# LSTM neighbour aggregation, then edge-conditioned message passing with layer normalisation

A Trainium2 kernel in raw Bass, and a series of changes to it. Each change is traced through the code, then its result is given.

The first block runs an LSTM over 17 steps and 13 node chunks: Pool gathers rows, PE transposes and multiplies, ACT applies the gates and DVE updates `cell` and `hidden`, with counting semaphores guarding each ring of slots. A second block adds a linear projection to `x1`, normalises it and writes the projected rows to `table`. The edge loop handles 104 groups of eight 128-edge tiles: a three-layer edge network on PE and ACT gives weights, DVE forms messages and one-hot selections, and PE sums them into a window of receivers that DVE adds to `acc`. If some edge misses its 80-wide window, the loop runs 79 rounds, shifting `dst` and turning `acc` by 80 each time. A last block multiplies `acc` by `w_out`, adds the residual, normalises and stores.

## The inputs

The reference program's inputs, by name, type and shape:

~~~text
x: float32 [6250, 128]
src: int32 [106250]
dst: int32 [106250]
edge_attr_4: float32 [106250, 4]
edge_attr_8: float32 [106250, 8]
L0_gnn_w_ih: float32 [512, 128]
L0_gnn_w_hh: float32 [512, 128]
L0_gnn_b_ih: float32 [512]
L0_gnn_b_hh: float32 [512]
L0_gnn_w_lin: float32 [128, 128]
L0_gnn_b_lin: float32 [128]
L1_gnn_W_up_s: float32 [32, 32]
L1_gnn_W_up_v: float32 [32, 32]
L1_gnn_A1: float32 [8, 64]
L1_gnn_b1: float32 [64]
L1_gnn_A2: float32 [64, 64]
L1_gnn_b2: float32 [64]
L1_gnn_A3: float32 [64, 128]
L1_gnn_W_out_s: float32 [64, 32]
L1_gnn_W_out_v: float32 [64, 32]
~~~

## The kernel

This version passes the check below.

~~~python
from contextlib import ExitStack
import numpy as np
import concourse.bass as bass
from concourse import mybir
F32 = mybir.dt.float32
I32 = mybir.dt.int32
BF16 = mybir.dt.bfloat16
ALU = mybir.AluOpType
ACT = mybir.ActivationFunctionType
P = 128
NODES, DIM, HID = 6250, 128, 128
EDGES = 106250
STEPS = EDGES // NODES
MUL = 32
NODE_TILES = -(-NODES // P)
NODE_COLS = NODE_TILES * P
LAST_ROWS = NODES - (NODE_TILES - 1) * P
CHUNK = 512
CHUNKS = [(c, min(CHUNK, NODE_COLS - c)) for c in range(0, NODE_COLS, CHUNK)]
NCH = len(CHUNKS)
WORK = [(t, c) for t in range(STEPS) for c in range(NCH)]
GATES = (0, 2, 1, 3)
GROUP = 8
HALF = GROUP // 2
SUPER = 64
EDGE_TILES = -(-(-(-EDGES // P)) // SUPER) * SUPER
NGROUP = EDGE_TILES // GROUP
WIN = 80
ROUNDS = -(-NODES // WIN)
TURN = ROUNDS * WIN
FAR = 1 << 24
PAIR = (4, 6, 7)
def window_bases():
    centre = (np.arange(EDGE_TILES) + 0.5) * P * NODES / EDGES
    base = np.clip(np.rint(centre - WIN / 2), 0, None).astype(int)
    width = max(base[g * GROUP + GROUP - 1] - base[g * GROUP] for g in range(NGROUP)) + WIN
    width += width % 2
    base = np.minimum(base, TURN - width)
    return base, width
BASE, GWIDTH = window_bases()
def build(nc, t):
    ctx = ExitStack()
    with ctx:
        def sb(name, shape, dt=F32, scope=ctx):
            return scope.enter_context(nc.sbuf_tensor(name, shape, dt))
        def ps(name, shape, dt=F32, scope=ctx):
            return scope.enter_context(nc.psum_tensor(name, shape, dt))
        def sem(name):
            return ctx.enter_context(nc.semaphore(name))
        x1 = sb("x1", [P, NODE_TILES, DIM])
        dst = sb("dst", [P, EDGE_TILES])
        rel = sb("rel", [P, EDGE_TILES])
        base_row = sb("base_row", [P, EDGE_TILES])
        src_index = sb("src_index", [P, EDGE_TILES], I32)
        attr = sb("attr", [P, 4, EDGE_TILES])
        node_iota = sb("node_iota", [P, WIN])
        ones = sb("ones", [P, P])
        ident = sb("ident", [P, P])
        eps = sb("eps", [P, 1])
        w_up = sb("w_up", [P, P])
        a1 = sb("a1", [P, GROUP * P])
        a2 = sb("a2", [P, P])
        a3 = sb("a3", [P, P])
        b12 = sb("b12", [P, 2])
        w_out = sb("w_out", [P, 3 * P])
        w_lin = sb("w_lin", [P, P])
        b_lin = sb("b_lin", [1, P])
        rounds_word = sb("rounds_word", [1, 1], I32)
        zeros = sb("zeros", [P, 3 * GWIDTH], BF16)
        stats = sb("stats", [P, NODE_TILES, 6])
        moments = sb("moments", [P, NODE_TILES, 2])
        rstd = sb("rstd", [P, NODE_TILES])
        banks = [ps(f"bank{i}", [P, 512]) for i in range(8)]
        s_const = sem("s_const")
        s_wait = [sem(f"s_gather{i}") for i in range(4)]
        with ExitStack() as scope:
            w_ih = sb("w_ih", [P, 4 * HID], scope=scope)
            w_hh = sb("w_hh", [P, 4 * HID], scope=scope)
            bias2 = sb("bias2", [P, 8], scope=scope)
            bias = sb("bias", [P, 4], scope=scope)
            seq_index = sb("seq_index", [P, NODE_TILES * STEPS], I32, scope=scope)
            dst_int = sb("dst_int", [P, EDGE_TILES], I32, scope=scope)
            inside = sb("inside", [P, EDGE_TILES], scope=scope)
            inside2 = sb("inside2", [P, EDGE_TILES], scope=scope)
            count = sb("count", [P, 1], scope=scope)
            missed = sb("missed", [1, 1], scope=scope)
            hidden = sb("hidden", [P, NODE_COLS], scope=scope)
            cell = sb("cell", [P, NODE_COLS], scope=scope)
            rows = sb("rows", [P, 4, 4, DIM], scope=scope)
            xt = sb("xt", [P, 2, CHUNK], scope=scope)
            act = sb("act", [P, 2, 4, CHUNK], scope=scope)
            tanh_c = sb("tanh_c", [P, 2, CHUNK], scope=scope)
            prod_ig = sb("prod_ig", [P, CHUNK], scope=scope)
            prod_fc = sb("prod_fc", [P, CHUNK], scope=scope)
            s_idx, s_wts, s_rest = sem("s_idx"), sem("s_wts"), sem("s_rest")
            s_turned, s_xt = sem("s_turned"), sem("s_xt")
            s_gate, s_act = sem("s_gate"), sem("s_act")
            s_cell, s_tanh, s_hidden = sem("s_cell"), sem("s_tanh"), sem("s_hidden")
            s_ig, s_fc, s_bias, s_prep = sem("s_ig"), sem("s_fc"), sem("s_bias"), sem("s_prep")
            s_count = sem("s_count")
            s_set = sem("s_set")
            turned_bank = [banks[6], banks[7]]
            gate_bank = banks[:6]
            with nc.Block() as block:
                @block.sync
                def _(sp):
                    sp.dma_start(seq_index[:], t["seq_index"]).then_inc(s_idx, 16)
                    for tile, name in ((ident, "ident"), (w_ih, "w_ih"), (w_hh, "w_hh"), (bias2, "bias2")):
                        sp.dma_start(tile[:], t[name]).then_inc(s_wts, 16)
                    sp.dma_start(dst_int[:], t["dst"]).then_inc(s_const, 16)
                    sp.dma_start(base_row[:], t["base_row"]).then_inc(s_const, 16)
                    sp.dma_start(node_iota[:], t["node_iota"]).then_inc(s_rest, 16)
                    sp.dma_start(x1[:].rearrange("p a d -> p (a d)"), t["x_nodes"]).then_inc(s_rest, 16)
                    sp.dma_start(src_index[:], t["src"]).then_inc(s_rest, 16)
                    sp.dma_start(attr[:].rearrange("p k e -> p (k e)"), t["attr4"]).then_inc(s_rest, 16)
                    for tile, name in ((w_up, "w_up"), (a1, "a1"), (a2, "a2"), (a3, "a3"), (b12, "b12"),
                                       (w_out, "w_out"), (w_lin, "w_lin"), (b_lin, "b_lin")):
                        sp.dma_start(tile[:], t[name]).then_inc(s_rest, 16)
                    sp.wait_ge(s_rest, 16 * 12)
                @block.gpsimd
                def _(pool):
                    pool.memset(ones[:], 1.0).then_inc(s_set, 1)
                    pool.memset(eps[:], 1e-5).then_inc(s_set, 1)
                    pool.memset(zeros[:], 0.0).then_inc(s_set, 1)
                    pool.wait_ge(s_idx, 16)
                    landed = [0] * 4
                    for k, (step, c) in enumerate(WORK):
                        if k >= 4:
                            pool.wait_ge(s_turned, k - 3)
                        c0, width = CHUNKS[c]
                        for j in range(width // P):
                            col = (c0 // P + j) * STEPS + step
                            pool.indirect_dma_start(
                                out=rows[:, k % 4, j, :], out_offset=None, in_=t["x"],
                                in_offset=bass.IndirectOffsetOnAxis(ap=seq_index[:, col:col + 1], axis=0),
                            ).then_inc(s_wait[k % 4], 16)
                @block.tensor
                def _(pe):
                    landed = [0] * 4
                    def turn(k):
                        c0, width = CHUNKS[WORK[k][1]]
                        landed[k % 4] += 16 * (width // P)
                        pe.wait_ge(s_wait[k % 4], landed[k % 4])
                        if k >= 2:
                            pe.wait_ge(s_xt, k - 1)
                        for j in range(width // P):
                            last = pe.transpose(turned_bank[k % 2][:, j * P:(j + 1) * P],
                                                rows[:, k % 4, j, :], ident[:])
                        last.then_inc(s_turned, 1)
                    pe.wait_ge(s_wts, 64)
                    turn(0)
                    for k, (step, c) in enumerate(WORK):
                        if k + 1 < len(WORK):
                            turn(k + 1)
                        c0, width = CHUNKS[c]
                        pe.wait_ge(s_xt, k + 1)
                        for q, gate in enumerate(GATES):
                            n = 4 * k + q
                            if n >= 6:
                                pe.wait_ge(s_act, n - 5)
                            out = gate_bank[n % 6][:, 0:width]
                            last = pe.matmul(out, w_ih[:, gate * HID:(gate + 1) * HID], xt[:, k % 2, 0:width],
                                             start=True, stop=(step == 0))
                            if step:
                                if q == 0:
                                    pe.wait_ge(s_hidden, k - NCH + 1)
                                last = pe.matmul(out, w_hh[:, gate * HID:(gate + 1) * HID],
                                                 hidden[:, c0:c0 + width], start=False, stop=True)
                            last.then_inc(s_gate, 1)
                    pe.wait_ge(s_prep, 5)
                    pe.wait_ge(s_set, 1)
                    pe.matmul(turned_bank[0][0:1, 0:1], count[:], ones[:, 0:1], start=True, stop=True).then_inc(s_count, 1)
                @block.scalar
                def _(act_e):
                    def tanh_cell(k):
                        c0, width = CHUNKS[WORK[k][1]]
                        act_e.wait_ge(s_cell, k + 1)
                        if k >= 2:
                            act_e.wait_ge(s_hidden, k - 1)
                        act_e.activation(tanh_c[:, k % 2, 0:width], cell[:, c0:c0 + width],
                                         ACT.Tanh).then_inc(s_tanh, 1)
                    act_e.wait_ge(s_bias, 1)
                    for k, (step, c) in enumerate(WORK):
                        width = CHUNKS[c][1]
                        for q, gate in enumerate(GATES):
                            n = 4 * k + q
                            if q == 0 and k >= 2:
                                act_e.wait_ge(s_hidden, k - 1)
                            act_e.wait_ge(s_gate, n + 1)
                            act_e.activation(act[:, k % 2, gate, 0:width], gate_bank[n % 6][:, 0:width],
                                             ACT.Tanh if gate == 2 else ACT.Sigmoid,
                                             bias=bias[:, gate:gate + 1]).then_inc(s_act, 1)
                        if k:
                            tanh_cell(k - 1)
                    tanh_cell(len(WORK) - 1)
                @block.vector
                def _(dve):
                    def copy_turned(k):
                        width = CHUNKS[WORK[k][1]][1]
                        dve.wait_ge(s_turned, k + 1)
                        if k >= 2:
                            dve.wait_ge(s_gate, 4 * (k - 1))
                        dve.tensor_copy(xt[:, k % 2, 0:width], turned_bank[k % 2][:, 0:width]).then_inc(s_xt, 1)
                    def new_hidden(k):
                        c0, width = CHUNKS[WORK[k][1]]
                        dve.wait_ge(s_tanh, k + 1)
                        dve.tensor_tensor(hidden[:, c0:c0 + width], act[:, k % 2, 3, 0:width],
                                          tanh_c[:, k % 2, 0:width], ALU.mult).then_inc(s_hidden, 1)
                    dve.wait_ge(s_wts, 64)
                    dve.tensor_tensor(bias[:], bias2[:, 0:4], bias2[:, 4:8], ALU.add).then_inc(s_bias, 1)
                    copy_turned(0)
                    for k, (step, c) in enumerate(WORK):
                        c0, width = CHUNKS[c]
                        if k + 1 < len(WORK):
                            copy_turned(k + 1)
                        if k:
                            new_hidden(k - 1)
                        here = cell[:, c0:c0 + width]
                        gates = act[:, k % 2, :, 0:width]
                        if step == 0:
                            dve.wait_ge(s_act, 4 * k + 2)
                            dve.tensor_tensor(here, gates[:, 0], gates[:, 2], ALU.mult).then_inc(s_cell, 1)
                            dve.wait_ge(s_act, 4 * k + 4)
                            continue
                        n = k - NCH + 1
                        dve.wait_ge(s_act, 4 * k + 2)
                        dve.wait_ge(s_cell, k)
                        dve.tensor_tensor(prod_ig[:, 0:width], gates[:, 0], gates[:, 2], ALU.mult).then_inc(s_ig, 1)
                        dve.wait_ge(s_act, 4 * k + 3)
                        dve.tensor_tensor(prod_fc[:, 0:width], gates[:, 1], here, ALU.mult).then_inc(s_fc, 1)
                        dve.wait_ge(s_ig, n)
                        dve.wait_ge(s_fc, n)
                        dve.tensor_tensor(here, prod_ig[:, 0:width], prod_fc[:, 0:width], ALU.add).then_inc(s_cell, 1)
                        dve.wait_ge(s_act, 4 * k + 4)
                    new_hidden(len(WORK) - 1)
                    dve.wait_ge(s_const, 32)
                    dve.tensor_copy(dst[:], dst_int[:]).then_inc(s_prep, 1)
                    dve.wait_ge(s_prep, 1)
                    dve.tensor_tensor(rel[:], dst[:], base_row[:], ALU.subtract).then_inc(s_prep, 1)
                    dve.wait_ge(s_prep, 2)
                    dve.tensor_scalar(inside[:], rel[:], 0.0, None, ALU.is_ge).then_inc(s_prep, 1)
                    dve.wait_ge(s_prep, 3)
                    dve.scalar_tensor_tensor(inside2[:], rel[:], float(WIN), inside[:], ALU.is_lt,
                                             ALU.mult).then_inc(s_prep, 1)
                    dve.wait_ge(s_prep, 4)
                    dve.tensor_reduce(count[:], inside2[:], mybir.AxisListType.X, ALU.add).then_inc(s_prep, 1)
                    dve.wait_ge(s_count, 1)
                    dve.tensor_scalar(missed[:], turned_bank[0][0:1, 0:1], float(EDGES), float(ROUNDS - 1),
                                      ALU.is_lt, ALU.mult).then_inc(s_prep, 1)
                    dve.wait_ge(s_prep, 6)
                    dve.tensor_scalar(rounds_word[:], missed[:], 1.0, None, ALU.add).then_inc(s_prep, 1)
                    dve.wait_ge(s_prep, 7)
            x1t = sb("x1t", [P, 2, P], scope=scope)
            up = sb("up", [P, 4, P], scope=scope)
            s_po, s_sum, s_mom, s_sqrt, s_rstd, s_norm = (sem(n) for n in (
                "s_po", "s_sum", "s_mom", "s_sqrt", "s_rstd", "s_norm"))
            s_st, s_x1t, s_x1c, s_upp, s_up = (sem(n) for n in ("s_st", "s_x1t", "s_x1c", "s_upp", "s_up"))
            s_table = [sem(f"s_table{i}") for i in range(4)]
            with nc.Block() as block:
                @block.tensor
                def _(pe):
                    for n in range(NODE_TILES):
                        if n >= 4:
                            pe.wait_ge(s_sum, n - 3)
                        out = banks[n % 4][:, 0:P]
                        pe.matmul(out, hidden[:, n * P:(n + 1) * P], w_lin[:], start=True, stop=False)
                        pe.matmul(out, ones[0:1, :], b_lin[:], start=False, stop=True).then_inc(s_po, 1)
                    for n in range(NODE_TILES):
                        pe.wait_ge(s_norm, n + 1)
                        if n >= 2:
                            pe.wait_ge(s_x1c, n - 1)
                        pe.transpose(banks[4 + n % 2][:, 0:P], x1[:, n, :], ident[:]).then_inc(s_x1t, 1)
                        pe.wait_ge(s_x1c, n + 1)
                        if n >= 2:
                            pe.wait_ge(s_up, n - 1)
                        pe.matmul(banks[6 + n % 2][:, 0:P], x1t[:, n % 2, :], w_up[:],
                                  start=True, stop=True).then_inc(s_upp, 1)
                @block.vector
                def _(dve):
                    for n in range(NODE_TILES):
                        dve.wait_ge(s_po, n + 1)
                        dve.tensor_tensor(x1[:, n, :], banks[n % 4][:, 0:P], x1[:, n, :], ALU.add).then_inc(s_sum, 1)
                        dve.wait_ge(s_sum, n + 1)
                        dve.bn_stats(stats[:, n, :], x1[:, n, :]).then_inc(s_st, 1)
                        dve.wait_ge(s_st, n + 1)
                        dve.bn_aggr(moments[:, n, :], stats[:, n, :]).then_inc(s_mom, 1)
                    dve.wait_ge(s_sqrt, 1)
                    dve.reciprocal(rstd[:], rstd[:]).then_inc(s_rstd, 1)
                    dve.wait_ge(s_rstd, 1)
                    for n in range(NODE_TILES):
                        dve.tensor_scalar(x1[:, n, :], x1[:, n, :], moments[:, n, 0:1], rstd[:, n:n + 1],
                                          ALU.subtract, ALU.mult).then_inc(s_norm, 1)
                def projected(act_e, n):
                    act_e.wait_ge(s_upp, n + 1)
                    if n >= 4:
                        act_e.wait_ge(s_table[n % 4], 16 * (n // 4))
                    act_e.activation(up[:, n % 4, :], banks[6 + n % 2][:, 0:P], ACT.Copy,
                                     scale=float(1 / np.sqrt(np.float32(MUL)))).then_inc(s_up, 1)
                @block.scalar
                def _(act_e):
                    act_e.wait_ge(s_mom, NODE_TILES)
                    act_e.activation(rstd[:], moments[:, :, 1], ACT.Sqrt, bias=eps[:]).then_inc(s_sqrt, 1)
                    for n in range(NODE_TILES):
                        act_e.wait_ge(s_x1t, n + 1)
                        if n >= 2:
                            act_e.wait_ge(s_upp, n - 1)
                        act_e.activation(x1t[:, n % 2, :], banks[4 + n % 2][:, 0:P], ACT.Copy).then_inc(s_x1c, 1)
                        if n:
                            projected(act_e, n - 1)
                    projected(act_e, NODE_TILES - 1)
                @block.sync
                def _(sp):
                    for n in range(NODE_TILES):
                        sp.wait_ge(s_up, n + 1)
                        sp.dma_start(t["table"][n * P:(n + 1) * P, :], up[:, n % 4, :]).then_inc(s_table[n % 4], 16)
                    for i in range(4):
                        sp.wait_ge(s_table[i], 16 * len(range(i, NODE_TILES, 4)))
        acc = sb("acc", [P, 3, TURN])
        feats = sb("feats", [P, 2, 512])
        h1 = sb("h1", [P, 2, 512])
        h2 = sb("h2", [P, 2, 512])
        sender = sb("sender", [P, 4, HALF, P])
        msg = sb("msg", [P, 2, HALF, 9, MUL])
        select = sb("select", [P, 2, HALF, 4, WIN])
        wrap = sb("wrap", [P, EDGE_TILES])
        e_rel, e_zero, e_turn = sem("e_rel"), sem("e_zero"), sem("e_turn")
        e_feats = [sem("e_feats0"), sem("e_feats1")]
        e_gather = [sem(f"e_gather{i}") for i in range(4)]
        e_p1, e_h1, e_p2, e_h2, e_w = (sem(n) for n in ("e_p1", "e_h1", "e_p2", "e_h2", "e_w"))
        e_sel, e_msg, e_half, e_group, e_acc = (sem(n) for n in ("e_sel", "e_msg", "e_half", "e_group", "e_acc"))
        e_sems = [e_rel, e_zero, e_turn, *e_feats, *e_gather, e_p1, e_h1, e_p2, e_h2, e_w,
                  e_sel, e_msg, e_half, e_group, e_acc]
        p1_bank, p2_bank = banks[0], banks[1]
        weight_bank, acc_bank = banks[2:5], banks[5:7]
        NHALF = 2 * NGROUP
        with nc.Block() as block:
            @block.gpsimd
            def _(pool):
                pool.memset(acc[:].rearrange("p a b -> p (a b)"), 0.0).then_inc(e_zero, 1)
                pool.wait_ge(e_zero, 1)
                pool.sem_clear(e_zero)
        rounds = nc.values_load(rounds_word[0:1, 0:1], min_val=1, max_val=ROUNDS)
        with nc.Fori(0, rounds):
            with nc.Block() as block:
                @block.sync
                def _(sp):
                    for s in range(EDGE_TILES // SUPER):
                        if s >= 2:
                            sp.wait_ge(e_p1, GROUP * (s - 1))
                        sp.dma_start(feats[:, s % 2, :], t["attr8"][s]).then_inc(e_feats[s % 2], 16)
                @block.gpsimd
                def _(pool):
                    for hg in range(NHALF):
                        if hg >= 4:
                            pool.wait_ge(e_msg, hg - 3)
                        for j in range(HALF):
                            tile = hg * HALF + j
                            pool.indirect_dma_start(
                                out=sender[:, hg % 4, j, :], out_offset=None, in_=t["table"],
                                in_offset=bass.IndirectOffsetOnAxis(ap=src_index[:, tile:tile + 1], axis=0),
                            ).then_inc(e_gather[hg % 4], 16)
                @block.tensor
                def _(pe):
                    def mlp1(g):
                        if g >= NGROUP:
                            return
                        s, b = divmod(g, SUPER // GROUP)
                        if b == 0:
                            pe.wait_ge(e_feats[s % 2], 16 * (s // 2 + 1))
                        if g:
                            pe.wait_ge(e_h1, g)
                        pe.matmul(p1_bank[:], a1[:, b * P:(b + 1) * P], feats[:, s % 2, :],
                                  start=True, stop=True).then_inc(e_p1, 1)
                    def mlp2(g):
                        if g >= NGROUP:
                            return
                        pe.wait_ge(e_h1, g + 1)
                        if g:
                            pe.wait_ge(e_h2, g)
                        pe.matmul(p2_bank[:], a2[:], h1[:, g % 2, :], start=True, stop=True).then_inc(e_p2, 1)
                    def mlp3(hg):
                        if hg >= NHALF:
                            return
                        g, half = divmod(hg, 2)
                        if half == 0:
                            pe.wait_ge(e_h2, g + 1)
                        if hg >= 3:
                            pe.wait_ge(e_msg, hg - 2)
                        for j in range(HALF):
                            channels = slice(64 * half, 64 * half + 64)
                            last = pe.matmul(weight_bank[hg % 3][:, j * P:(j + 1) * P],
                                             h2[channels, g % 2, j * P:(j + 1) * P],
                                             a3[channels, :], start=True, stop=True)
                        last.then_inc(e_w, 1)
                    def sum_receivers(hg):
                        g, half = divmod(hg, 2)
                        bank = acc_bank[g % 2]
                        if half == 0:
                            if g >= 2:
                                pe.wait_ge(e_acc, g - 1)
                            pe.matmul(bank[:, 0:3 * GWIDTH], zeros[:, 0:P], zeros[:], start=True, stop=False,
                                      skip_group_check=True)
                        pe.wait_ge(e_sel, hg + 1)
                        pe.wait_ge(e_msg, hg + 1)
                        for j in range(HALF):
                            tile = hg * HALF + j
                            off = int(BASE[tile] - BASE[g * GROUP])
                            m = msg[:, hg % 2, j]
                            sel = select[:, hg % 2, j]
                            pe.matmul(bank[:, off:off + WIN], m[:, 0:4, :], sel[:, 0, :],
                                      start=False, stop=False, skip_group_check=True)
                            for i in range(3):
                                lo = GWIDTH * (1 + i // 2) + off
                                last = pe.matmul(bank[64 * (i % 2):64 * (i % 2) + 64, lo:lo + WIN],
                                                 m[:, PAIR[i]:PAIR[i] + 2, :], sel[:, i + 1, :],
                                                 start=False, stop=(half == 1 and j == HALF - 1 and i == 2),
                                                 skip_group_check=True)
                        last.then_inc(e_half, 1)
                    for g in range(3):
                        mlp1(g)
                        if g >= 1:
                            mlp2(g - 1)
                    for hg in range(2):
                        mlp3(hg)
                    for g in range(NGROUP):
                        mlp1(g + 3)
                        mlp2(g + 2)
                        for half in range(2):
                            mlp3(2 * g + 2 + half)
                            sum_receivers(2 * g + half)
                @block.scalar
                def _(act_e):
                    def silu1(g):
                        if g >= NGROUP:
                            return
                        act_e.wait_ge(e_p1, g + 1)
                        if g >= 2:
                            act_e.wait_ge(e_p2, g - 1)
                        act_e.activation(h1[:, g % 2, :], p1_bank[:], ACT.Silu, bias=b12[:, 0:1]).then_inc(e_h1, 1)
                    def silu2(g):
                        if g >= NGROUP:
                            return
                        act_e.wait_ge(e_p2, g + 1)
                        if g >= 2:
                            act_e.wait_ge(e_w, 2 * (g - 1))
                        act_e.activation(h2[:, g % 2, :], p2_bank[:], ACT.Silu, bias=b12[:, 1:2]).then_inc(e_h2, 1)
                    silu1(0)
                    for g in range(NGROUP):
                        silu1(g + 1)
                        silu2(g)
                @block.vector
                def _(dve):
                    dve.tensor_tensor(rel[:], dst[:], base_row[:], ALU.subtract).then_inc(e_rel, 1)
                    dve.wait_ge(e_rel, 1)
                    def selections(hg):
                        if hg >= NHALF:
                            return
                        if hg >= 2:
                            dve.wait_ge(e_half, hg - 1)
                        for j in range(HALF):
                            tile = hg * HALF + j
                            for k in range(4):
                                last = dve.tensor_scalar(select[:, hg % 2, j, k, :], node_iota[:],
                                                         rel[:, tile:tile + 1], attr[:, k, tile:tile + 1],
                                                         ALU.is_equal, ALU.mult)
                        last.then_inc(e_sel, 1)
                    def messages(hg):
                        dve.wait_ge(e_w, hg + 1)
                        dve.wait_ge(e_gather[hg % 4], 16 * HALF * (hg // 4 + 1))
                        m = msg[:, hg % 2]
                        w = weight_bank[hg % 3][:].rearrange("p (j v u) -> p j v u", j=HALF, v=4)
                        row = sender[:, hg % 4].rearrange("p j (k u) -> p j k u", k=4)
                        dve.tensor_tensor(m[:, :, 0, :], row[:, :, 0, :], w[:, :, 0, :], ALU.mult)
                        dve.tensor_tensor(m[:, :, 5:8:2, :], row[:, :, 0:1, :].to_broadcast([P, HALF, 2, MUL]),
                                          w[:, :, 1:2, :].to_broadcast([P, HALF, 2, MUL]), ALU.mult)
                        dve.tensor_tensor(m[:, :, 1:4, :], row[:, :, 1:4, :],
                                          w[:, :, 2:3, :].to_broadcast([P, HALF, 3, MUL]), ALU.mult)
                        last = dve.tensor_tensor(m[:, :, 4:9:2, :], row[:, :, 1:4, :],
                                                 w[:, :, 3:4, :].to_broadcast([P, HALF, 3, MUL]), ALU.mult)
                        last.then_inc(e_msg, 1)
                    def add_group(g):
                        dve.wait_ge(e_half, 2 * g + 2)
                        if g:
                            dve.wait_ge(e_group, g)
                        at = int(BASE[g * GROUP])
                        dve.tensor_tensor(acc[:, 0:2, at:at + GWIDTH], acc[:, 0:2, at:at + GWIDTH],
                                          acc_bank[g % 2][:, 0:2 * GWIDTH].rearrange("p (a n) -> p a n", a=2),
                                          ALU.add).then_inc(e_group, 1)
                        dve.tensor_tensor(acc[0:64, 2, at:at + GWIDTH], acc[0:64, 2, at:at + GWIDTH],
                                          acc_bank[g % 2][0:64, 2 * GWIDTH:3 * GWIDTH], ALU.add).then_inc(e_acc, 1)
                        dve.wait_ge(e_acc, g + 1)
                    selections(0)
                    for hg in range(NHALF):
                        messages(hg)
                        selections(hg + 1)
                        if hg % 2 == 0 and hg:
                            add_group(hg // 2 - 1)
                    add_group(NGROUP - 1)
                    dve.tensor_scalar(dst[:], dst[:], -float(WIN), None, ALU.add).then_inc(e_rel, 1)
                    dve.wait_ge(e_rel, 2)
                    dve.tensor_scalar(wrap[:], dst[:], 0.0, float(TURN), ALU.is_lt, ALU.mult).then_inc(e_rel, 1)
                    dve.wait_ge(e_rel, 3)
                    dve.tensor_tensor(dst[:], dst[:], wrap[:], ALU.add).then_inc(e_rel, 1)
                    dve.wait_ge(e_rel, 4)
            with nc.Block() as block:
                @block.sync
                def _(sp):
                    turned = t["turned"].rearrange("(p a) n -> p a n", p=P)
                    with sp.If(rounds > 1):
                        sp.dma_start(turned, acc[:]).then_inc(e_turn, 16)
                        sp.wait_ge(e_turn, 16)
                        sp.dma_start(acc[:, :, 0:TURN - WIN], turned[:, :, WIN:TURN]).then_inc(e_turn, 16)
                        sp.dma_start(acc[:, :, TURN - WIN:TURN], turned[:, :, 0:WIN]).then_inc(e_turn, 16)
                        sp.wait_ge(e_turn, 48)
            with nc.Block() as block:
                @block.gpsimd
                def _(pool):
                    with pool.If(rounds > 1):
                        pool.dma_reset(range(e_gather[0].num, e_gather[3].num + 1))
                        for s in e_sems:
                            pool.sem_clear(s)
        f_po, f_sum, f_mom, f_sqrt, f_rstd, f_norm, f_st, f_out, f_w = (sem(n) for n in (
            "f_po", "f_sum", "f_mom", "f_sqrt", "f_rstd", "f_norm", "f_st", "f_out", "f_w"))
        scale = float(1 / np.sqrt(np.float32(2 * MUL))) / 10.0
        with nc.Block() as block:
            @block.tensor
            def _(pe):
                pe.wait_ge(f_w, 3)
                for n in range(NODE_TILES):
                    if n >= 4:
                        pe.wait_ge(f_sum, 2 * (n - 3))
                    out, c0 = banks[n % 4], n * P
                    c1 = min(c0 + P, TURN)
                    pe.matmul(out[:, 0:P], acc[:, 0, c0:c1], w_out[:, 0:P], start=True, stop=False)
                    pe.matmul(out[:, 0:P], acc[:, 1, c0:c1], w_out[:, P:2 * P], start=False, stop=False)
                    pe.matmul(out[:, 0:P], acc[0:64, 2, c0:c1], w_out[0:64, 2 * P:3 * P],
                              start=False, stop=True).then_inc(f_po, 1)
            @block.vector
            def _(dve):
                for row, col in ((0, P), (64, P), (MUL, 2 * P)):
                    view = w_out[row:row + MUL, col:col + P]
                    dve.tensor_scalar(view, view, float(1 / np.sqrt(np.float32(3))), None, ALU.mult).then_inc(f_w, 1)
                for n in range(NODE_TILES):
                    dve.wait_ge(f_po, n + 1)
                    out = banks[n % 4]
                    dve.scalar_tensor_tensor(x1[:, n, 0:MUL], out[:, 0:MUL], scale, x1[:, n, 0:MUL],
                                             ALU.mult, ALU.add).then_inc(f_sum, 1)
                    dve.scalar_tensor_tensor(x1[:, n, MUL:].rearrange("p (u i) -> p u i", i=3),
                                             out[:, MUL:P].rearrange("p (i u) -> p u i", i=3), scale,
                                             x1[:, n, MUL:].rearrange("p (u i) -> p u i", i=3),
                                             ALU.mult, ALU.add).then_inc(f_sum, 1)
                    dve.wait_ge(f_sum, 2 * n + 2)
                    dve.bn_stats(stats[:, n, :], x1[:, n, :]).then_inc(f_st, 1)
                    dve.wait_ge(f_st, n + 1)
                    dve.bn_aggr(moments[:, n, :], stats[:, n, :]).then_inc(f_mom, 1)
                dve.wait_ge(f_sqrt, 1)
                dve.reciprocal(rstd[:], rstd[:]).then_inc(f_rstd, 1)
                dve.wait_ge(f_rstd, 1)
                for n in range(NODE_TILES):
                    dve.tensor_scalar(x1[:, n, :], x1[:, n, :], moments[:, n, 0:1], rstd[:, n:n + 1],
                                      ALU.subtract, ALU.mult).then_inc(f_norm, 1)
            @block.scalar
            def _(act_e):
                act_e.wait_ge(f_mom, NODE_TILES)
                act_e.activation(rstd[:], moments[:, :, 1], ACT.Sqrt, bias=eps[:]).then_inc(f_sqrt, 1)
            @block.sync
            def _(sp):
                step, full = 12, NODE_TILES - 1
                for n in range(0, full, step):
                    sp.wait_ge(f_norm, n + step)
                    sp.dma_start(t["out"][n * P:(n + step) * P, :].rearrange("(a p) d -> p a d", p=P),
                                 x1[:, n:n + step, :]).then_inc(f_out, 16)
                sp.wait_ge(f_norm, NODE_TILES)
                sp.dma_start(t["out"][full * P:NODES, :], x1[0:LAST_ROWS, full, :]).then_inc(f_out, 16)
                sp.wait_ge(f_out, 16 * (full // step + 1))
def lay_out(i):
    a = {}
    a["x"] = i["x"]
    pad = NODE_COLS - NODES
    a["x_nodes"] = np.pad(i["x"], ((0, pad), (0, 0))).reshape(NODE_TILES, P, DIM).transpose(1, 0, 2)
    a["x_nodes"] = a["x_nodes"].reshape(P, NODE_TILES * DIM)
    a["seq_index"] = (np.pad(i["dst"].reshape(NODES, STEPS), ((0, pad), (0, 0)))
                      .reshape(NODE_TILES, P, STEPS).transpose(1, 0, 2).reshape(P, NODE_TILES * STEPS))
    epad = EDGE_TILES * P - EDGES
    a["dst"] = np.pad(i["dst"], (0, epad), constant_values=FAR).reshape(EDGE_TILES, P).T
    a["src"] = np.pad(i["src"], (0, epad)).reshape(EDGE_TILES, P).T
    a["attr4"] = (np.pad(i["edge_attr_4"], ((0, epad), (0, 0))).reshape(EDGE_TILES, P, 4)
                  .transpose(1, 2, 0).reshape(P, 4 * EDGE_TILES))
    a["attr8"] = (np.pad(i["edge_attr_8"], ((0, epad), (0, 0)))
                  .reshape(EDGE_TILES // SUPER, SUPER // GROUP, 2, HALF, P, 8)
                  .transpose(0, 1, 2, 5, 3, 4).reshape(EDGE_TILES // SUPER, P, HALF * P))
    a["w_ih"] = i["L0_gnn_w_ih"].T
    a["w_hh"] = i["L0_gnn_w_hh"].T
    a["bias2"] = np.concatenate([i["L0_gnn_b_ih"].reshape(4, HID).T, i["L0_gnn_b_hh"].reshape(4, HID).T], axis=1)
    a["w_lin"] = i["L0_gnn_w_lin"].T
    a["b_lin"] = i["L0_gnn_b_lin"].reshape(1, HID)
    up = np.zeros((P, P), np.float32)
    up[0:MUL, 0:MUL] = i["L1_gnn_W_up_s"]
    for k in range(3):
        up[MUL + k::3, MUL * (k + 1):MUL * (k + 2)] = i["L1_gnn_W_up_v"]
    a["w_up"] = up
    a1 = np.zeros((P, GROUP, 2, 64), np.float32)
    a2 = np.zeros((P, P), np.float32)
    for b in range(GROUP):
        for r in range(2):
            a1[16 * b + 8 * r:16 * b + 8 * r + 8, b, r] = i["L1_gnn_A1"]
    for r in range(2):
        a2[64 * r:64 * r + 64, 64 * r:64 * r + 64] = i["L1_gnn_A2"]
    a["a1"] = a1.reshape(P, GROUP * P)
    a["a2"] = a2
    a["a3"] = np.concatenate([i["L1_gnn_A3"], i["L1_gnn_A3"]])
    a["b12"] = np.stack([np.concatenate([i["L1_gnn_b1"]] * 2), np.concatenate([i["L1_gnn_b2"]] * 2)], axis=1)
    ws, wv = i["L1_gnn_W_out_s"], i["L1_gnn_W_out_v"]
    w = np.zeros((3, P, P), np.float32)
    w[0, 0:MUL, 0:MUL] = ws[0:MUL]
    for k in range(3):
        cols = slice(MUL * (k + 1), MUL * (k + 2))
        w[0, cols, cols] = wv[MUL:]
        s3, v1 = (64 * k, 64 * k + MUL) if k < 2 else (MUL, 0)
        w[1 + k // 2, s3:s3 + MUL, 0:MUL] = ws[MUL:]
        w[1 + k // 2, v1:v1 + MUL, cols] = wv[0:MUL]
    a["w_out"] = w.transpose(1, 0, 2).reshape(P, 3 * P)
    a["ident"] = np.eye(P, dtype=np.float32)
    a["base_row"] = np.broadcast_to(BASE.astype(np.float32), (P, EDGE_TILES))
    a["node_iota"] = np.broadcast_to(np.arange(WIN, dtype=np.float32), (P, WIN))
    return {k: np.ascontiguousarray(v) for k, v in a.items()}
def kernel(**inputs):
    import concourse.bacc as bacc
    from concourse.bass_utils import run_bass_kernel_spmd
    arrays = lay_out({k: np.asarray(v) for k, v in inputs.items()})
    nc = bacc.Bacc("TRN2", target_bir_lowering=False, num_devices=1)
    t = {k: nc.dram_tensor(k + "_in", v.shape, mybir.dt.from_np(v.dtype), kind="ExternalInput").ap()
         for k, v in arrays.items()}
    t["table"] = nc.dram_tensor("table", (NODE_COLS, P), F32, kind="Internal").ap()
    t["turned"] = nc.dram_tensor("turned", (3 * P, TURN), F32, kind="Internal").ap()
    t["out"] = nc.dram_tensor("out", (NODES, DIM), F32, kind="ExternalOutput").ap()
    build(nc, t)
    result = run_bass_kernel_spmd(nc, [{k + "_in": v for k, v in arrays.items()}], core_ids=[0])
    return result.results[0]["out"]
~~~

## The check

Each version is built for the chip and then run in the instruction-level simulator with its race detector on. The run must end, and the outputs must be finite and agree with the reference within bounds. A version can fail by a data race (a PSUM bank conflict among them), a semaphore race, a deadlock, NaN or inf, wrong values, a read of memory that it has not written, or a refusal by the build. The simulator fills memory that was never written with NaN and refuses most reads of bytes that still belong to an earlier tile.

## Change 1, to the kernel above

~~~diff
--- before.py
+++ after.py
@@ -387,10 +387,10 @@
                         if hg >= 3:
                             pe.wait_ge(e_msg, hg - 2)
                         for j in range(HALF):
-                            channels = slice(64 * half, 64 * half + 64)
+                            q, r = divmod(half * HALF + j, 2)
                             last = pe.matmul(weight_bank[hg % 3][:, j * P:(j + 1) * P],
-                                             h2[channels, g % 2, j * P:(j + 1) * P],
-                                             a3[channels, :], start=True, stop=True)
+                                             h2[64 * r:64 * r + 64, g % 2, q * P:(q + 1) * P],
+                                             a3[64 * r:64 * r + 64, :], start=True, stop=True)
                         last.then_inc(e_w, 1)
                     def sum_receivers(hg):
                         g, half = divmod(hg, 2)
@@ -502,23 +502,21 @@
                     dve.wait_ge(e_rel, 3)
                     dve.tensor_tensor(dst[:], dst[:], wrap[:], ALU.add).then_inc(e_rel, 1)
                     dve.wait_ge(e_rel, 4)
-            with nc.Block() as block:
-                @block.sync
-                def _(sp):
-                    turned = t["turned"].rearrange("(p a) n -> p a n", p=P)
-                    with sp.If(rounds > 1):
+            with nc.If(rounds > 1):
+                with nc.Block() as block:
+                    @block.sync
+                    def _(sp):
+                        turned = t["turned"].rearrange("(p a) n -> p a n", p=P)
                         sp.dma_start(turned, acc[:]).then_inc(e_turn, 16)
                         sp.wait_ge(e_turn, 16)
                         sp.dma_start(acc[:, :, 0:TURN - WIN], turned[:, :, WIN:TURN]).then_inc(e_turn, 16)
                         sp.dma_start(acc[:, :, TURN - WIN:TURN], turned[:, :, 0:WIN]).then_inc(e_turn, 16)
                         sp.wait_ge(e_turn, 48)
-            with nc.Block() as block:
-                @block.gpsimd
-                def _(pool):
-                    with pool.If(rounds > 1):
-                        pool.dma_reset(range(e_gather[0].num, e_gather[3].num + 1))
-                        for s in e_sems:
-                            pool.sem_clear(s)
+                nc.all_engine_barrier()
+                nc.gpsimd.dma_reset(range(e_gather[0].num, e_gather[3].num + 1))
+                for s in e_sems:
+                    nc.gpsimd.sem_clear(s)
+                nc.all_engine_barrier()
         f_po, f_sum, f_mom, f_sqrt, f_rstd, f_norm, f_st, f_out, f_w = (sem(n) for n in (
             "f_po", "f_sum", "f_mom", "f_sqrt", "f_rstd", "f_norm", "f_st", "f_out", "f_w"))
         scale = float(1 / np.sqrt(np.float32(2 * MUL))) / 10.0
@@ -587,8 +585,8 @@
     a["attr4"] = (np.pad(i["edge_attr_4"], ((0, epad), (0, 0))).reshape(EDGE_TILES, P, 4)
                   .transpose(1, 2, 0).reshape(P, 4 * EDGE_TILES))
     a["attr8"] = (np.pad(i["edge_attr_8"], ((0, epad), (0, 0)))
-                  .reshape(EDGE_TILES // SUPER, SUPER // GROUP, 2, HALF, P, 8)
-                  .transpose(0, 1, 2, 5, 3, 4).reshape(EDGE_TILES // SUPER, P, HALF * P))
+                  .reshape(EDGE_TILES // SUPER, SUPER // GROUP, HALF, 2, P, 8)
+                  .transpose(0, 1, 3, 5, 2, 4).reshape(EDGE_TILES // SUPER, P, HALF * P))
     a["w_ih"] = i["L0_gnn_w_ih"].T
     a["w_hh"] = i["L0_gnn_w_hh"].T
     a["bias2"] = np.concatenate([i["L0_gnn_b_ih"].reshape(4, HID).T, i["L0_gnn_b_hh"].reshape(4, HID).T], axis=1)
~~~

The change has mlp3 read tile pairs from alternating 64-row halves of h2, reorders attr8 in lay_out, and moves the turn and semaphore reset under one nc.If(rounds > 1) with all-engine barriers. Two things are to be checked: whether attr8, h2 and weight_bank agree on each edge tile's place, and whether every e_sems clear is ordered after all its waits and before the next round's increments.

The new reshape splits a group's eight tiles as `HALF, 2`, so tile 2q+r uses `attr8` columns q * P and, through `a1`, rows 64r of `h2`. `divmod(half * HALF + j, 2)` returns that q and r, and column block j of `weight_bank[hg % 3]` is what `messages` reads, so the places agree. The clears follow SP's `sp.wait_ge(e_turn, 48)` and stand between two all-engine barriers, so they are ordered too.

What decides is how one half's four matmuls share a bank. For j = 0 to 3, r is 0, 1, 0, 1: the stationary operands start at partitions 0 and 64, two different row tiles, while each output covers 128 columns on all 128 partitions of one bank. The waits on `e_h2` and `e_msg` stand before j = 0; none stands between the four.

The Trainium skill (TensorE: Matmul & The Clock Gate) says matmuls in distinct row groups run concurrently; its page PSUM — Partial Sum Buffer says different row tiles may not access one bank at once, and software must order them. In the first `mlp3(0)`, j = 1 collides with j = 0.

Verdict: it fails with a data race.

Result: the version failed with a data race.

~~~text
PsumBankConflict: PSUM bank conflict (core 0): PE WRITE(bank2) and the earlier PE WRITE(bank2) both use PSUM bank 2, partitions 0-31, and nothing orders them: the earlier instruction is PE instruction #2752 and engine PE is only synchronized with PE instructions through #2749. PSUM collision: two Tensor Engine matmuls from different row tiles (stationary operands at SBUF partitions 0 and 64, tiling mode 64x128) write the same PSUM bank quadrant (partitions 0-127 and 0-127) without ordering. The PE array runs different row tiles of one tiling mode concurrently; on trn2 this is NRT error 1004 (PSUM_COLLISION) at 4 or more fp32 columns per matmul and silently wrong sums at 1-2 columns. Order the two with a semaphore wait, or put them on different banks. (neuron-cc's scheduler fences such pairs, in a pass concourse does not run; Tile serializes the accesses to each PSUM bank.)
[cut]
~~~

## Change 2, to the kernel above

~~~diff
--- before.py
+++ after.py
@@ -29,7 +29,6 @@
 ROUNDS = -(-NODES // WIN)
 TURN = ROUNDS * WIN
 FAR = 1 << 24
-PAIR = (4, 6, 7)
 def window_bases():
     centre = (np.arange(EDGE_TILES) + 0.5) * P * NODES / EDGES
     base = np.clip(np.rint(centre - WIN / 2), 0, None).astype(int)
@@ -320,7 +319,7 @@
         h1 = sb("h1", [P, 2, 512])
         h2 = sb("h2", [P, 2, 512])
         sender = sb("sender", [P, 4, HALF, P])
-        msg = sb("msg", [P, 2, HALF, 9, MUL])
+        msg = sb("msg", [P, 2, HALF, 4, 2, MUL])
         select = sb("select", [P, 2, HALF, 4, WIN])
         wrap = sb("wrap", [P, EDGE_TILES])
         e_rel, e_zero, e_turn = sem("e_rel"), sem("e_zero"), sem("e_turn")
@@ -387,10 +386,10 @@
                         if hg >= 3:
                             pe.wait_ge(e_msg, hg - 2)
                         for j in range(HALF):
-                            channels = slice(64 * half, 64 * half + 64)
+                            q, r = divmod(half * HALF + j, 2)
                             last = pe.matmul(weight_bank[hg % 3][:, j * P:(j + 1) * P],
-                                             h2[channels, g % 2, j * P:(j + 1) * P],
-                                             a3[channels, :], start=True, stop=True)
+                                             h2[64 * r:64 * r + 64, g % 2, q * P:(q + 1) * P],
+                                             a3[64 * r:64 * r + 64, :], start=True, stop=True)
                         last.then_inc(e_w, 1)
                     def sum_receivers(hg):
                         g, half = divmod(hg, 2)
@@ -407,12 +406,12 @@
                             off = int(BASE[tile] - BASE[g * GROUP])
                             m = msg[:, hg % 2, j]
                             sel = select[:, hg % 2, j]
-                            pe.matmul(bank[:, off:off + WIN], m[:, 0:4, :], sel[:, 0, :],
+                            pe.matmul(bank[:, off:off + WIN], m[:, :, 0, :], sel[:, 0, :],
                                       start=False, stop=False, skip_group_check=True)
                             for i in range(3):
                                 lo = GWIDTH * (1 + i // 2) + off
                                 last = pe.matmul(bank[64 * (i % 2):64 * (i % 2) + 64, lo:lo + WIN],
-                                                 m[:, PAIR[i]:PAIR[i] + 2, :], sel[:, i + 1, :],
+                                                 m[:, 0:i + 2:i + 1, 1, :], sel[:, i + 1, :],
                                                  start=False, stop=(half == 1 and j == HALF - 1 and i == 2),
                                                  skip_group_check=True)
                         last.then_inc(e_half, 1)
@@ -502,30 +501,28 @@
                     dve.wait_ge(e_rel, 3)
                     dve.tensor_tensor(dst[:], dst[:], wrap[:], ALU.add).then_inc(e_rel, 1)
                     dve.wait_ge(e_rel, 4)
-            with nc.Block() as block:
-                @block.sync
-                def _(sp):
-                    turned = t["turned"].rearrange("(p a) n -> p a n", p=P)
-                    with sp.If(rounds > 1):
+            with nc.If(rounds > 1):
+                with nc.Block() as block:
+                    @block.sync
+                    def _(sp):
+                        turned = t["turned"].rearrange("(p a) n -> p a n", p=P)
                         sp.dma_start(turned, acc[:]).then_inc(e_turn, 16)
                         sp.wait_ge(e_turn, 16)
                         sp.dma_start(acc[:, :, 0:TURN - WIN], turned[:, :, WIN:TURN]).then_inc(e_turn, 16)
                         sp.dma_start(acc[:, :, TURN - WIN:TURN], turned[:, :, 0:WIN]).then_inc(e_turn, 16)
                         sp.wait_ge(e_turn, 48)
-            with nc.Block() as block:
-                @block.gpsimd
-                def _(pool):
-                    with pool.If(rounds > 1):
-                        pool.dma_reset(range(e_gather[0].num, e_gather[3].num + 1))
-                        for s in e_sems:
-                            pool.sem_clear(s)
+                nc.all_engine_barrier()
+                nc.gpsimd.dma_reset(range(e_gather[0].num, e_gather[3].num + 1))
+                for s in e_sems:
+                    nc.gpsimd.sem_clear(s)
+                nc.all_engine_barrier()
         f_po, f_sum, f_mom, f_sqrt, f_rstd, f_norm, f_st, f_out, f_w = (sem(n) for n in (
             "f_po", "f_sum", "f_mom", "f_sqrt", "f_rstd", "f_norm", "f_st", "f_out", "f_w"))
         scale = float(1 / np.sqrt(np.float32(2 * MUL))) / 10.0
         with nc.Block() as block:
             @block.tensor
             def _(pe):
-                pe.wait_ge(f_w, 3)
+                pe.wait_ge(f_w, 2)
                 for n in range(NODE_TILES):
                     if n >= 4:
                         pe.wait_ge(f_sum, 2 * (n - 3))
@@ -537,8 +534,8 @@
                               start=False, stop=True).then_inc(f_po, 1)
             @block.vector
             def _(dve):
-                for row, col in ((0, P), (64, P), (MUL, 2 * P)):
-                    view = w_out[row:row + MUL, col:col + P]
+                for half in range(2):
+                    view = w_out[64 * half + MUL:64 * half + 2 * MUL, P:3 * P]
                     dve.tensor_scalar(view, view, float(1 / np.sqrt(np.float32(3))), None, ALU.mult).then_inc(f_w, 1)
                 for n in range(NODE_TILES):
                     dve.wait_ge(f_po, n + 1)
@@ -587,8 +584,8 @@
     a["attr4"] = (np.pad(i["edge_attr_4"], ((0, epad), (0, 0))).reshape(EDGE_TILES, P, 4)
                   .transpose(1, 2, 0).reshape(P, 4 * EDGE_TILES))
     a["attr8"] = (np.pad(i["edge_attr_8"], ((0, epad), (0, 0)))
-                  .reshape(EDGE_TILES // SUPER, SUPER // GROUP, 2, HALF, P, 8)
-                  .transpose(0, 1, 2, 5, 3, 4).reshape(EDGE_TILES // SUPER, P, HALF * P))
+                  .reshape(EDGE_TILES // SUPER, SUPER // GROUP, HALF, 2, P, 8)
+                  .transpose(0, 1, 3, 5, 2, 4).reshape(EDGE_TILES // SUPER, P, HALF * P))
     a["w_ih"] = i["L0_gnn_w_ih"].T
     a["w_hh"] = i["L0_gnn_w_hh"].T
     a["bias2"] = np.concatenate([i["L0_gnn_b_ih"].reshape(4, HID).T, i["L0_gnn_b_hh"].reshape(4, HID).T], axis=1)
@@ -616,9 +613,9 @@
     for k in range(3):
         cols = slice(MUL * (k + 1), MUL * (k + 2))
         w[0, cols, cols] = wv[MUL:]
-        s3, v1 = (64 * k, 64 * k + MUL) if k < 2 else (MUL, 0)
-        w[1 + k // 2, s3:s3 + MUL, 0:MUL] = ws[MUL:]
-        w[1 + k // 2, v1:v1 + MUL, cols] = wv[0:MUL]
+        row = 64 * (k % 2)
+        w[1 + k // 2, row:row + MUL, cols] = wv[0:MUL]
+        w[1 + k // 2, row + MUL:row + 2 * MUL, 0:MUL] = ws[MUL:]
     a["w_out"] = w.transpose(1, 0, 2).reshape(P, 3 * P)
     a["ident"] = np.eye(P, dtype=np.float32)
     a["base_row"] = np.broadcast_to(BASE.astype(np.float32), (P, EDGE_TILES))
~~~

The change gives msg a four-by-two slot layout, reorders attr8, h2 reads and w_out rows with their scaling, and puts the turn and reset under nc.If(rounds > 1). Two things are to be checked: whether the w_out rows scaled under f_w are those holding ws[MUL:], and whether messages writes msg in the shape and slots that sum_receivers reads.

In `lay_out` the new `row` is 0, 64, 0 for k = 0, 1, 2, so `ws[MUL:]` lies at rows 32-63 and 96-127 of block 1 and rows 32-63 of block 2. The two views scale rows 32-63 and 96-127 of columns `P:3 * P`, which are those rows and otherwise zeros. Two increments of `f_w` meet a wait of 2. This place agrees.

`msg` is now [P, 2, HALF, 4, 2, MUL]. `m[:, :, 0, :]` takes one of two 32-element runs in each of four slots: the runs start 64 elements apart and do not join. That leaves two free dimensions in the stationary operand of `pe.matmul`, which, without a DoubleRow `perf_mode`, the build accepts only with a single free dimension. Before, `m[:, 0:4, :]` was one run of 128. The build stops at this line.

`messages` is also left on the old layout: it slices `5:8:2` from an axis of four. `mlp3` moreover puts two row tiles in one bank. The PE function stands before the DVE function, and the bank fault needs a run, so the operand is met first.

Verdict: the build refuses it.

Result: the version was refused by the build.

~~~text
AssertionError: matmul: the stationary operand (lhsT) lowers to [[2048, 128], [64, 4], [1, 32]], which must be a [K, M] pattern with exactly one free dimension (got 3 dims including the partition dim); slice or rearrange lhsT so its free dims merge (the compiler back end: "RHS AP can only have one free dimension")
  line 634, in kernel: build(nc, t)
  line 361, in build: @block.tensor
  line 429, in _: sum_receivers(2 * g + half)
  line 409, in sum_receivers: pe.matmul(bank[:, off:off + WIN], m[:, :, 0, :], sel[:, 0, :],
~~~

## Change 3, to the kernel above

~~~diff
--- before.py
+++ after.py
@@ -502,30 +502,28 @@
                     dve.wait_ge(e_rel, 3)
                     dve.tensor_tensor(dst[:], dst[:], wrap[:], ALU.add).then_inc(e_rel, 1)
                     dve.wait_ge(e_rel, 4)
-            with nc.Block() as block:
-                @block.sync
-                def _(sp):
-                    turned = t["turned"].rearrange("(p a) n -> p a n", p=P)
-                    with sp.If(rounds > 1):
+            with nc.If(rounds > 1):
+                with nc.Block() as block:
+                    @block.sync
+                    def _(sp):
+                        turned = t["turned"].rearrange("(p a) n -> p a n", p=P)
                         sp.dma_start(turned, acc[:]).then_inc(e_turn, 16)
                         sp.wait_ge(e_turn, 16)
                         sp.dma_start(acc[:, :, 0:TURN - WIN], turned[:, :, WIN:TURN]).then_inc(e_turn, 16)
                         sp.dma_start(acc[:, :, TURN - WIN:TURN], turned[:, :, 0:WIN]).then_inc(e_turn, 16)
                         sp.wait_ge(e_turn, 48)
-            with nc.Block() as block:
-                @block.gpsimd
-                def _(pool):
-                    with pool.If(rounds > 1):
-                        pool.dma_reset(range(e_gather[0].num, e_gather[3].num + 1))
-                        for s in e_sems:
-                            pool.sem_clear(s)
+                nc.all_engine_barrier()
+                nc.gpsimd.dma_reset(range(e_gather[0].num, e_gather[3].num + 1))
+                for s in e_sems:
+                    nc.gpsimd.sem_clear(s)
+                nc.all_engine_barrier()
         f_po, f_sum, f_mom, f_sqrt, f_rstd, f_norm, f_st, f_out, f_w = (sem(n) for n in (
             "f_po", "f_sum", "f_mom", "f_sqrt", "f_rstd", "f_norm", "f_st", "f_out", "f_w"))
         scale = float(1 / np.sqrt(np.float32(2 * MUL))) / 10.0
         with nc.Block() as block:
             @block.tensor
             def _(pe):
-                pe.wait_ge(f_w, 3)
+                pe.wait_ge(f_w, 2)
                 for n in range(NODE_TILES):
                     if n >= 4:
                         pe.wait_ge(f_sum, 2 * (n - 3))
@@ -537,8 +535,8 @@
                               start=False, stop=True).then_inc(f_po, 1)
             @block.vector
             def _(dve):
-                for row, col in ((0, P), (64, P), (MUL, 2 * P)):
-                    view = w_out[row:row + MUL, col:col + P]
+                for half in range(2):
+                    view = w_out[64 * half + MUL:64 * half + 2 * MUL, P:3 * P]
                     dve.tensor_scalar(view, view, float(1 / np.sqrt(np.float32(3))), None, ALU.mult).then_inc(f_w, 1)
                 for n in range(NODE_TILES):
                     dve.wait_ge(f_po, n + 1)
~~~

The change moves the turn and semaphore reset under nc.If(rounds > 1) with all-engine barriers, and scales w_out through two views instead of three, with f_w awaited at 2. Two things are to be checked: whether the barriers order each e_sems clear between its last wait and its next increment, and whether the scaled w_out rows are those where lay_out puts ws[MUL:].

`rounds` is loaded once before `nc.Fori`, so every engine takes the same side of `nc.If(rounds > 1)`. When it is taken, SP passes `sp.wait_ge(e_turn, 48)`, the first barrier joins all engines, Pool clears, and the second barrier holds everyone until that is done; the next trip's increments come later. When it is skipped there is no next trip, and no later line uses an `e_` semaphore. The reset holds, and two increments of `f_w` meet its wait of 2.

`lay_out` is unchanged: `s3, v1` is (0, 32), (64, 96), (32, 0) for k = 0, 1, 2. So `ws[MUL:]` lies at rows 0-31 and 64-95 of block 1 and rows 32-63 of block 2. The loop now scales rows 32-63 and 96-127 of columns `P:3 * P`.

In block 2 that covers `ws[MUL:]`. In block 1 it covers `wv[0:MUL]` for k = 0 and 1 instead. Two of the three `ws[MUL:]` terms enter columns 0-31 larger by √3, and two vector components receive a term smaller by √3, for every node.

Verdict: it gives wrong values.

Result: the version gave wrong values.

~~~text
output 0 (6250, 128): relative error 2.192e-01 (under 2e-2 is asked for); farthest at (3494, 26): -3.411118984222412 for -1.8405333757400513
~~~

## Change 4, to the kernel above

~~~diff
--- before.py
+++ after.py
@@ -587,8 +587,8 @@
     a["attr4"] = (np.pad(i["edge_attr_4"], ((0, epad), (0, 0))).reshape(EDGE_TILES, P, 4)
                   .transpose(1, 2, 0).reshape(P, 4 * EDGE_TILES))
     a["attr8"] = (np.pad(i["edge_attr_8"], ((0, epad), (0, 0)))
-                  .reshape(EDGE_TILES // SUPER, SUPER // GROUP, 2, HALF, P, 8)
-                  .transpose(0, 1, 2, 5, 3, 4).reshape(EDGE_TILES // SUPER, P, HALF * P))
+                  .reshape(EDGE_TILES // SUPER, SUPER // GROUP, HALF, 2, P, 8)
+                  .transpose(0, 1, 3, 5, 2, 4).reshape(EDGE_TILES // SUPER, P, HALF * P))
     a["w_ih"] = i["L0_gnn_w_ih"].T
     a["w_hh"] = i["L0_gnn_w_hh"].T
     a["bias2"] = np.concatenate([i["L0_gnn_b_ih"].reshape(4, HID).T, i["L0_gnn_b_hh"].reshape(4, HID).T], axis=1)
@@ -616,9 +616,9 @@
     for k in range(3):
         cols = slice(MUL * (k + 1), MUL * (k + 2))
         w[0, cols, cols] = wv[MUL:]
-        s3, v1 = (64 * k, 64 * k + MUL) if k < 2 else (MUL, 0)
-        w[1 + k // 2, s3:s3 + MUL, 0:MUL] = ws[MUL:]
-        w[1 + k // 2, v1:v1 + MUL, cols] = wv[0:MUL]
+        row = 64 * (k % 2)
+        w[1 + k // 2, row:row + MUL, cols] = wv[0:MUL]
+        w[1 + k // 2, row + MUL:row + 2 * MUL, 0:MUL] = ws[MUL:]
     a["w_out"] = w.transpose(1, 0, 2).reshape(P, 3 * P)
     a["ident"] = np.eye(P, dtype=np.float32)
     a["base_row"] = np.broadcast_to(BASE.astype(np.float32), (P, EDGE_TILES))
~~~

The change alters only lay_out: attr8 interleaves the tiles of a group differently, and the second w_out block places ws[MUL:] and wv[0:MUL] in other rows. Two things are to be checked: whether mlp3 pairs each tile's h2 channels and columns with the new attr8 order, and whether the w_out rows match the PAIR slots of msg and the rows scaled under f_w.

The new `attr8` puts tile 2q+r of a group at channel half r and column block q. `mlp3` is unchanged: for tile 4 * half + j it reads `h2` at `slice(64 * half, 64 * half + 64)` and columns j * P, where tile 2j + half now lies. Half 0 reads tiles 0, 2, 4, 6 for 0, 1, 2, 3; half 1 reads 1, 3, 5, 7 for 4, 5, 6, 7. Only tiles 0 and 7 match. The other six are multiplied in `messages` by the weights of other edges, and these wrong products go into `acc`.

The second place adds a fault in the last block. `PAIR` is (4, 6, 7), and `messages` fills slots 4, 6, 8 with vector times `w[:, :, 3:4, :]` and slots 5, 7 with scalar times `w[:, :, 1:2, :]`. For k = 0 and 1, rows `row` to `row + MUL` hold slots 4 and 6, which belong to `ws[MUL:]`, yet now meet `wv[0:MUL]`. The 1/√3 scaling of rows 0-31 and 64-95 falls on `wv[0:MUL]` too.

The edge weights go wrong first, inside the loop; both faults reach the output.

Verdict: it gives wrong values.

Result: the version gave wrong values.

~~~text
output 0 (6250, 128): relative error 7.168e-01 (under 2e-2 is asked for); farthest at (4300, 14): 3.380525588989258 for -1.5971131324768066
~~~

## Change 5, to the kernel above

~~~diff
--- before.py
+++ after.py
@@ -217,13 +217,12 @@
                             new_hidden(k - 1)
                         here = cell[:, c0:c0 + width]
                         gates = act[:, k % 2, :, 0:width]
+                        dve.wait_ge(s_act, 4 * k + 2)
                         if step == 0:
-                            dve.wait_ge(s_act, 4 * k + 2)
                             dve.tensor_tensor(here, gates[:, 0], gates[:, 2], ALU.mult).then_inc(s_cell, 1)
                             dve.wait_ge(s_act, 4 * k + 4)
                             continue
                         n = k - NCH + 1
-                        dve.wait_ge(s_act, 4 * k + 2)
                         dve.wait_ge(s_cell, k)
                         dve.tensor_tensor(prod_ig[:, 0:width], gates[:, 0], gates[:, 2], ALU.mult).then_inc(s_ig, 1)
                         dve.wait_ge(s_act, 4 * k + 3)
@@ -245,7 +244,7 @@
                     dve.wait_ge(s_prep, 4)
                     dve.tensor_reduce(count[:], inside2[:], mybir.AxisListType.X, ALU.add).then_inc(s_prep, 1)
                     dve.wait_ge(s_count, 1)
-                    dve.tensor_scalar(missed[:], turned_bank[0][0:1, 0:1], float(EDGES), float(ROUNDS - 1),
+                    dve.tensor_scalar(missed[:], banks[0][0:1, 0:1], float(EDGES), float(ROUNDS - 1),
                                       ALU.is_lt, ALU.mult).then_inc(s_prep, 1)
                     dve.wait_ge(s_prep, 6)
                     dve.tensor_scalar(rounds_word[:], missed[:], 1.0, None, ALU.add).then_inc(s_prep, 1)
~~~

The change hoists the s_act wait above the step == 0 branch, and computes missed from banks[0] instead of turned_bank[0]. Two things are to be checked: whether both branches still wait for s_act at 4 * k + 2 before reading gates, and whether the word that missed reads is the one that the count matmul, signalled by s_count, writes.

`dve.wait_ge(s_act, 4 * k + 2)` now stands once, before the test of `step`. ACT works through `GATES` = (0, 2, 1, 3), so two increments of item k cover gates 0 and 2, and the product of those gates follows the wait in both branches.

The count matmul writes `turned_bank[0]`, which is `banks[6]`; `missed` reads `banks[0]`, a different word. `banks[0]` was last written for n = 882, gate 1 of item 220. DVE has already waited for `s_act` at 884, so that write and ACT's read are over, and PE's remaining matmul goes to `banks[6]`. The word is written and nothing races.

It is a forget-gate sum of 256 products, which would have to average 415 to reach `float(EDGES)` = 106250. `ALU.is_lt` gives 1, `missed` 78 and `rounds_word` 79, whatever the count. That is the general path: 79 shifts of 80 make 6320 = `TURN`, so each `dst` meets its 80-wide window exactly once, and `acc` ends where it began. Padding at `FAR` never matches. The receiver sums stay right; where one trip would have done, 79 now run.

Verdict: it passes the check.

Result: the version passed the check.

## Change 6, to the kernel above

~~~diff
--- before.py
+++ after.py
@@ -512,13 +512,11 @@
                         sp.dma_start(acc[:, :, 0:TURN - WIN], turned[:, :, WIN:TURN]).then_inc(e_turn, 16)
                         sp.dma_start(acc[:, :, TURN - WIN:TURN], turned[:, :, 0:WIN]).then_inc(e_turn, 16)
                         sp.wait_ge(e_turn, 48)
-            with nc.Block() as block:
-                @block.gpsimd
-                def _(pool):
-                    with pool.If(rounds > 1):
-                        pool.dma_reset(range(e_gather[0].num, e_gather[3].num + 1))
-                        for s in e_sems:
-                            pool.sem_clear(s)
+                nc.all_engine_barrier()
+                nc.gpsimd.dma_reset(range(e_gather[0].num, e_gather[3].num + 1))
+                for s in e_sems:
+                    nc.gpsimd.sem_clear(s)
+                nc.all_engine_barrier()
         f_po, f_sum, f_mom, f_sqrt, f_rstd, f_norm, f_st, f_out, f_w = (sem(n) for n in (
             "f_po", "f_sum", "f_mom", "f_sqrt", "f_rstd", "f_norm", "f_st", "f_out", "f_w"))
         scale = float(1 / np.sqrt(np.float32(2 * MUL))) / 10.0
~~~

The change replaces the gpsimd block guarded by pool.If(rounds > 1) with a barrier, dma_reset, the e_sems clears and another barrier, written directly in the body of the sync block's nc.Block. Two things are to be checked: whether the reset is correct when rounds is 1, and whether instructions placed there run after SP's e_turn waits, with every engine meeting both barriers.

The barriers, `dma_reset` and the clears now carry no condition, so they also run when `rounds` is 1. By then `messages` has waited on `e_gather[hg % 4]` for all 208 half groups, so no gather is in flight. After `nc.Fori` the code waits only on `f_` semaphores, so an extra clear changes nothing that is read.

Both `nc.all_engine_barrier()` calls stand outside the sync function and outside `sp.If`, so every engine has both in its stream whatever `rounds` is. All of `e_turn`'s increments and its waits at 16 and 48 lie in SP's `sp.If` body, which is wholly on one side of the barrier pair. In source order it comes first: SP passes 48, the first barrier joins the engines, Pool clears, and the second barrier keeps the next trip's increments behind the clears.

The count does not even rest on that side: one reset lies between any two turns, so each turn starts from 0 and reaches 16 and then 48. The other `e_` counts are cleared after their block's last wait.

Verdict: it passes the check.

Result: the version passed the check.
